# A change to a kernel

A Trainium2 kernel in raw Bass. Each change is traced through the code before it is run; then its result is given, and at the end why.

## The inputs

From the reference program:

~~~python
kernel_name = 'mk_cond_seq_d4_seqx_r4_95fc21'
~~~

The reference program's inputs, by name, type and shape:

~~~text
x: float32 [8, 512, 256]
itok_B_34_63: int32 [8]
fside_Bx16xSxS_0: float32 [8, 16, 512, 512]
itok_B_0_15: int32 [8]
condB_theta: float32 [8]
condB_phi: float32 [8]
mask_Bx1xSxS_bk0: bool [8, 1, 512, 512]
L0_cond_W_ada: float32 [256, 512]
L0_cond_b_ada: float32 [512]
L0_cond_Wq: float32 [256, 256]
L0_cond_bq: float32 [256]
L0_cond_Wk: float32 [256, 256]
L0_cond_bk: float32 [256]
L0_cond_Wv: float32 [256, 256]
L0_cond_bv: float32 [256]
L0_cond_Wo: float32 [256, 256]
L0_cond_bo: float32 [256]
L0_cond_W1: float32 [256, 1024]
L0_cond_b1: float32 [1024]
L0_cond_W2: float32 [1024, 256]
L0_cond_b2: float32 [256]
L0_cond_g2: float32 [256]
L0_cond_beta2: float32 [256]
L1_cond_down_W: float32 [64, 256]
L1_cond_down_b: float32 [64]
L1_cond_up_W: float32 [256, 64]
L1_cond_up_b: float32 [256]
L1_cond_expert_W: float32 [16, 64, 64]
L1_cond_expert_b: float32 [16, 64]
L1_cond_domain_emb: float32 [16, 64]
L1_cond_ln_gamma: float32 [256]
L1_cond_ln_beta: float32 [256]
L3_cond_down_W: float32 [64, 256]
L3_cond_down_b: float32 [64]
L3_cond_up_W: float32 [256, 64]
L3_cond_up_b: float32 [256]
L3_cond_expert_W: float32 [16, 64, 64]
L3_cond_expert_b: float32 [16, 64]
L3_cond_domain_emb: float32 [16, 64]
L3_cond_ln_gamma: float32 [256]
L3_cond_ln_beta: float32 [256]
~~~

## The kernel

This version passes the check below. Parts that the changes do not touch are left out, as marked.

~~~python
from contextlib import ExitStack
import numpy as np
import concourse.bass as bass
from concourse import mybir
F32 = mybir.dt.float32
BF16 = mybir.dt.bfloat16
F32R = mybir.dt.float32r
I32 = mybir.dt.int32
U8 = mybir.dt.uint8
ALU = mybir.AluOpType
ACT = mybir.ActivationFunctionType
P = 128
B, S, D, H, HD, F = 8, 512, 256, 16, 16, 1024
A, E = 64, 16
QT = S // P
DC = D // P
FC = F // P
# ... lines 18 to 22 left out
EPS = 1e-5
# ... lines 24 to 37 left out
] + [f"L{n}_cond_{w}" for n in (1, 3) for w in (
    "down_W", "down_b", "up_W", "up_b", "expert_W", "expert_b", "domain_emb", "ln_gamma", "ln_beta")]
BY_FEATURE = ("b_ada", "bq", "bk", "bo", "b1", "b2", "g2", "beta2")
# ... lines 41 to 47 stand in the diff
AT_PARTS = TOP - 45056
AT_Q, AT_K = AT_PARTS + 12288, AT_PARTS + 28672
SHARED = [
# ... lines 51 to 55 left out
HALVES = (slice(0, A), slice(A, P))
# ... lines 57 to 60 left out
        self.sem, self.per, self.ahead = sem, per, ahead
# ... lines 62 to 68 left out
        bias=d["fside_Bx16xSxS_0"].rearrange("b h (t p) k -> p (b h) t k", p=P),
# ... lines 70 to 76 left out
    def sb(name, shape, dt=F32):
        return ctx.enter_context(nc.sbuf_tensor(name, shape, dt))
    def sem(name):
        return ctx.enter_context(nc.semaphore(name))
# ... lines 81 to 83 left out
    tok, dom = toks[:, 0], toks[:, 1]
# ... lines 85 to 102 left out
    def link(ins):
        n[0] += 1
        ins.then_inc(dve_step, 1)
        dve.wait_ge(dve_step, n[0])
# ... lines 107 to 160 left out
    return dict(load=load, load_weights=load_weights, angles=angles, domains=domains, rotations=rotations, modulation=modulation,
                sines_of=sines_of, modulate=modulate)
# ... lines 163 to 188 left out
FIRST_F = 2
FIRST_T = [use[:2] for use in LAST].index(("T", 1))
def keep_busy(pe, bank, w, times):
    for _ in range(times):
        pe.matmul(bank[:, 0:w.shape[-1]], w[:, 0:P], w, start=True, stop=True)
# ... lines 194 to 206 left out
        def sb(name, shape, dt=F32):
            return ctx.enter_context(nc.sbuf_tensor(name, shape, dt))
        def ps(name):
            return ctx.enter_context(nc.psum_tensor(name, [P, 512], F32))
        def sem(name):
            return ctx.enter_context(nc.semaphore(name))
# ... lines 213 to 217 left out
        mv = sb("mv", [P, QT, 2])
        std = sb("std", [P, QT])
        rstd = sb("rstd", [P, QT])
# ... lines 221 to 230 left out
        bias = k["big"]
# ... lines 232 to 247 left out
        stat_done = Count(sem("stat_done"), 1, 1)
# ... lines 249 to 601 left out
            def link(ins):
                links[0] += 1
                ins.then_inc(dve_link, 1)
                dve.wait_ge(dve_link, links[0])
# ... lines 606 to 617 left out
            def take_turned(b, n):
                h, t = n // QT, n % QT
                dve.wait_ge(turned.sem, turned.at(b, n + 1))
                dve.wait_ge(weighed.sem, weighed.at(b, h // G - (h % G == 0)))
                dve.tensor_copy(pt[:, pt_slot(h), :, t * P:(t + 1) * P],
                                t_bank[n % 2][:, :].rearrange("p (c q) -> p c q", c=QT)).then_inc(evac[1].sem, 1)
# ... lines 624 to 748 left out
            dve.tensor_copy(ident_bf[:], k["ident"][:]).then_inc(ident_bf_made, 1)
# ... lines 750 to 775 left out
            def take_turned(b, n):
                h, t = n // QT, n % QT
                act.wait_ge(turned.sem, turned.at(b, n + 1))
                act.wait_ge(weighed.sem, weighed.at(b, h // G - (h % G == 0)))
                act.copy(pt[:, pt_slot(h), :, t * P:(t + 1) * P],
                         t_bank[n % 2][:, :].rearrange("p (c q) -> p c q", c=QT)).then_inc(evac[0].sem, 1)
# ... lines 782 to 861 left out
            def link(b, ins):
                links[0] += 1
                ins.then_inc(pool_link, 1)
                pool.wait_ge(pool_link, links[0] if isinstance(b, int) else (b - 1) * per_link + links[0])
# ... lines 866 to 1009 left out
    w2 = big[:, 1].rearrange("p i (f n) -> p (i f) n", n=D)
    return w2, big[:, 2, 0:DC]
def network_block(nc, d, v, k, x1_dram):
    with ExitStack() as ctx:
        def sb(name, shape, dt=F32):
            return ctx.enter_context(nc.sbuf_tensor(name, shape, dt))
        def sem(name):
            return ctx.enter_context(nc.semaphore(name))
        w1h, w1l = k["w1h"], k["w1l"]
        w2h, w2l = (k[n] for n in ("w2h", "w2l"))
        uw = sb("uw", [P, 3, D])
        up_b = sb("up_b", [P, 2, DC, B])
        turn = sb("turn", [P, 3, DC, B])
        turn_part = sb("turn_part", [P, DC, B])
        _, x1t = raw_views(k["big"])
        x1r = sb("x1r", [P, DC, S])
        x2 = sb("x2", [P, DC, S])
        x4 = sb("x4", [P, DC, S])
        xh = sb("xh", [P, 3, QT, D])
        feat, hh, hl = k["xt"], k["xth"], k["xtl"]
        NGT = 4
        g = k["big"][:, 0]
        gh, gl = (sb(n, [P, FC, S], F32R) for n in ("gh", "gl"))
        hid = sb("hid", [P, S])
        x3 = k["big"][:, 1].rearrange("p (l c) s -> p l c s", l=2)
        res = nc.alloc_sbuf_tensor_at("res", [P, QT, D], F32, offset=AT_Q + 8192)
        stats = sb("stats3", [P, 3, QT, 6])
        mv = sb("mv3", [P, 3, QT, 2])
        std = sb("std3", [P, 3, QT])
        rstd = sb("rstd3", [P, 3, QT])
        eps = sb("eps3", [P, 1])
        bank = [ctx.enter_context(nc.psum_tensor(f"bank{i}", [P, 512], F32)) for i in range(8)]
        def count(name, per, made=0):
            return Count(sem(name), per, -made)
        def wait(eng, signal, j, n):
            value = signal.at(j, n)
            if value > 0:
                eng.wait_ge(signal.sem, value)
        x1t_in = Count(k["x1t_in"], 16, -16)
        x1r_in, stored = count("x1r_in", 16), count("stored", 16)
        to_t = [count(f"to_t{i}", 1, made=int(i == 0)) for i in range(3)]
        bn_done = [count(f"bn_done{i}", 1, made=int(i == 0)) for i in range(3)]
        stat_done = [count(f"stat_done{i}", 1, made=int(i == 0)) for i in range(3)]
        std_done = [count("std_done0", 1, made=1)]
        shifted = [None] + [count(f"shifted{i}", 1) for i in (1, 2)]
        rstd_done = [count(f"rstd_done{i}", 1, made=int(i == 0)) for i in range(3)]
        norm_done = [count(f"norm_done{i}", 1, made=int(i == 0)) for i in range(3)]
        to_f = [count(f"to_f{i}", 1, made=int(i == 0)) for i in range(2)]
        feat_done = [count(f"feat_done{i}", DC, made=DC * int(i == 0)) for i in range(2)]
        hh_done, hl_done = count("hh_done", DC, made=DC), count("hl_done", DC, made=DC)
        w1_done = count("w1_done", FC, made=FIRST_F)
        g_done, gh_done, gl_done = count("g_done", FC, made=FIRST_F), count("gh_done", FC), count("gl_done", FC)
        w2_done = count("w2_done", DC)
        x2_done = count("x2_done", DC)
        turn_made = sem("turn_made")
        x4_done = count("x4_done", DC)
        down_done = [count(f"down_done{i}", 1) for i in range(2)]
        gelu_done = count("gelu_done", 1)
        composed, uw_done = sem("composed"), sem("uw_done")
        bias_composed, bias_made = sem("bias_composed"), sem("bias_made")
        up_done = [count(f"up_done{i}", 1) for i in range(2)]
        x3_done = [count(f"x3_done{i}", DC) for i in range(2)]
        scaled, out_made = count("scaled", 1), count("out_made", 1)
        eps_set, half_set = sem("eps_set"), sem("half_set")
# ... lines 1074 to 1093 stand in the diff
            return 2 * l + h + 1
        dve_apart = sem("dve_apart3")
        pool_apart = sem("pool_apart3")
        sp_apart = sem("sp_apart3")
        assert nc.sbuf_bytes_remaining >= TOP - AT_PARTS
# ... lines 1099 to 1105 stand in the diff
        def on(j, lag):
            return not isinstance(j, int) or 0 <= j - lag < B
        def features(tokens, i):
            return tokens.rearrange("p (f c) -> p c f", c=DC) if i == 2 else tokens.rearrange("p (c f) -> p c f", c=DC)
        def halves(tokens):
            return tokens.rearrange("p (c f) -> p c f", c=DC)
        @block.sync
        def _(sp):
# ... lines 1114 to 1120 left out
            def store(j):
                wait(sp, out_made, j, 1)
                apart(sp, sp_apart)
                sp.dma_start(v["out"][:, bass.ds(j, 1)].rearrange("p o t k -> p (o t) k"), res[:]
                             ).then_inc(stored.sem, 16)
# ... lines 1126 to 1133 left out
            for j in range(0, 3):
                iteration(j)
            for j in range(3, B - 2):
# ... lines 1137 to 1150 stand in the diff
            T_BANK = (6, 2, 4)
            def to_tokens(j, i, src, ready):
                wait(pe, ready, j, ready.per)
                if i == 0:
# ... lines 1155 to 1164 stand in the diff
                    for c in range(DC):
                        at = (t % 2) * D + c * P
                        last = pe.transpose(bank[T_BANK[i] + t // 2][:, at:at + P], src[:, c, t * P:(t + 1) * P],
                                            ident[:])
                last.then_inc(to_t[i].sem, 1)
            def to_features(j, i):
                wait(pe, norm_done[i], j, 1)
                if i == 0:
                    wait(pe, x4_done, j - 3, DC)
# ... lines 1174 to 1177 left out
                last.then_inc(to_f[i].sem, 1)
# ... lines 1179 to 1230 left out
            def compose(places):
                for at, j, l in places:
                    pe.matmul(bank[at][HALVES[l], 0:D], k["expert_w"][HALVES[l], j], k["up_w"][HALVES[l], l],
                              start=True, stop=True, tile_position=(A * l, A * l)).then_inc(composed, 1)
# ... lines 1235 to 1246 left out
            def iteration(j):
                if on(j, 2):
                    to_tokens(j - 2, 1, x3[:, 0], x3_done[0])
                for n in range(2 * FC):
# ... lines 1251 to 1258 left out
                    if n == TOKENS_AT and j == 1:
                        compose_biases()
                    if n == TO_ROTATE_AT and on(j, 2):
# ... lines 1262 to 1339 stand in the diff
            def gelu_high(j, f):
                wait(dve, g_done, j, f + 1)
                if f == 0:
                    wait(dve, w2_done, j - 1, DC)
                wait(dve, gl_done, j - 1, f + 1)
                dve.tensor_copy(gh[:, f], g[:, f % NGT]).then_inc(gh_done.sem, 1)
# ... lines 1346 to 1348 left out
            def turn_coefficients():
                cos, sin = k["rot"][:, 0], k["rot"][:, 1]
                gamma, beta = k["gamma_f"], k["beta_f"]
# ... lines 1352 to 1359 left out
            def take_turned(j):
                wait(dve, feat_done[1], j, DC)
                for c in range(DC):
                    dve.scalar_tensor_tensor(x4[:, c], bank[3 - c][:, :], turn[:, 1, c, j:j + 1], feat[:, c], ALU.mult, ALU.add
                                             ).then_inc(x4_done.sem, 1)
# ... lines 1365 to 1376 left out
            def take_up(j, l, at=None):
                at = (4, 6)[l] if at is None else at
                for c in range(DC):
                    add(up_done[l], j, 1, at + c, c, up_b[:, l, :, j], (x2, x4)[l], x3[:, l],
                        x3_done[l])
            def take_network(j, c):
                if c == 0:
                    wait(dve, x1r_in, j, 16)
                    wait(dve, x3_done[0], j - 1, DC)
                add(w2_done, j, c + 1, c, c, k["b2"], x1r, x2, x2_done)
            def tile(i, t):
                return bank[(6, 2, 4)[i] + t // 2][:, (t % 2) * D:(t % 2 + 1) * D]
# ... lines 1389 to 1413 left out
            def iteration(j):
                if on(j, 2):
                    statistics(j - 2, 1)
                for n in range(2 * FC):
# ... lines 1418 to 1427 left out
                    for m, i in ((3, 1), (4, 2), (NORMALISE3_AT, 0)):
                        if n == m and on(j, NORM_LAG[i]):
# ... lines 1430 to 1445 stand in the diff
            dve.memset(eps[:], EPS).then_inc(eps_set, 1)
            dve.memset(minus_half[:], -0.5).then_inc(half_set, 1)
            for j in range(0, 3):
# ... lines 1449 to 1472 stand in the diff
                for t in range(ET):
                    last = dve.bn_stats(end_stats[:, l, ET * h + t], bank[END_B[h]][:, t * D:(t + 1) * D])
# ... lines 1475 to 1478 left out
                dve.tensor_scalar(end_std[:, l, ET * h:ET * (h + 1)], end_mv[:, l, ET * h:ET * (h + 1), 1], EPS, None, ALU.add
                                  ).then_inc(end_shifted, 1)
            def last_normalise(h):
                dve.wait_ge(end_root, nth(0, h))
                for t in range(ET):
                    last = dve.tensor_scalar(end_xh[0][:, ET * h + t], bank[END_B[h]][:, t * D:(t + 1) * D],
# ... lines 1485 to 1490 stand in the diff
                    last = dve.scalar_tensor_tensor(features(end_xh[1][:, n], 2), halves(bank[END_B[h]][:, t * D:(t + 1) * D]),
                                                    end_mv[:, 1, n, 0:1], features(k["gamma"], 2), ALU.subtract, ALU.mult)
                link(last)
            def last_output(h):
                dve.wait_ge(end_root, nth(1, h))
                for t in range(ET):
                    n = ET * h + t
# ... lines 1498 to 1529 stand in the diff
            def gelu(j, f):
                wait(act, w1_done, j, f + 1)
                if f >= NGT:
                    wait(act, gl_done, j, f - NGT + 1)
                    wait(act, gh_done, j, f - NGT + 1)
                else:
                    wait(act, gl_done, j - 1, f + NGT + 1)
                act.activation(g[:, f % NGT], bank[f % 2][:, :], ACT.Gelu_apprx_sigmoid, bias=k["b1"][:, f:f + 1]
                               ).then_inc(g_done.sem, 1)
            def hidden(places, rows, at):
                for j, l in places:
                    wait(act, down_done[l], j, 1)
                act.activation(hid[rows], bank[at][rows, :], ACT.Gelu, bias=k["down_b"][rows, 0:1]).then_inc(gelu_done.sem, 1)
            def take_composed(n, made, at, slot, rows):
                act.wait_ge(composed, made)
# ... lines 1545 to 1551 left out
            def network_input(j):
                wait(act, to_f[0], j, 1)
                wait(act, x4_done, j - 3, DC)
                for dst, done in ((hh, hh_done), (feat, feat_done[0])):
                    for c in range(DC):
                        act.activation(dst[:, c], bank[2 + c][:, :], ACT.Identity, bias=k["beta2"][:, c:c + 1],
                                       scale=k["g2"][:, c:c + 1]).then_inc(done.sem, 1)
            def rotation_input(j):
                wait(act, to_f[1], j, 1)
                act.wait_ge(turn_made, 2)
                wait(act, hl_done, j + 2, DC)
                for c in range(DC):
                    act.activation(feat[:, c], bank[2 + c][:, :], ACT.Identity, bias=turn[:, 2, c, j:j + 1],
                                   scale=turn[:, 0, c, j:j + 1]).then_inc(feat_done[1].sem, 1)
            def iteration(j):
                for n in range(2 * FC):
                    if n < FC and on(j, 0) and (j > 0 or n >= FIRST_F):
                        gelu(j, n)
                    if n == DEVIATION3_AT and on(j, -1):
                        deviation(j + 1, 0)
                    if n == TO_ROTATE_AT and on(j, 2):
# ... lines 1573 to 1584 stand in the diff
            act.wait_ge(k["late_in"], 16)
            for j in range(0, 3):
# ... lines 1587 to 1620 stand in the diff
                wait(pool, gh_done, j, f + 1)
                if f == 0:
                    wait(pool, w2_done, j - 1, DC)
                pool.tensor_tensor(gl[:, f], g[:, f % NGT], gh[:, f], ALU.subtract).then_inc(gl_done.sem, 1)
            def network_low(j):
                for c in range(DC):
                    wait(pool, feat_done[0], j, c + 1)
                    pool.tensor_tensor(hl[:, c], feat[:, c], hh[:, c], ALU.subtract).then_inc(hl_done.sem, 1)
            def inverse_root(j, i):
                wait(pool, shifted[i], j, 1)
                pool.tensor_tensor(rstd[:, i], std[:, i], minus_half[:], ALU.pow).then_inc(rstd_done[i].sem, 1)
            def output(j):
                scale(j)
                shift(j)
            def scale(j):
                wait(pool, norm_done[2], j, 1)
                wait(pool, stored, j - 1, 16)
                pool.tensor_tensor(res[:], xh[:, 2], k["gamma"][:, None, :].to_broadcast([P, QT, D]), ALU.mult
                                   ).then_inc(scaled.sem, 1)
            def shift(j):
                wait(pool, scaled, j, 1)
                pool.tensor_tensor(res[:], res[:], k["beta"][:, None, :].to_broadcast([P, QT, D]), ALU.add
                                   ).then_inc(out_made.sem, 1)
            def iteration(j):
                for n in range(2 * FC):
                    if n < FC and on(j, 0):
                        gelu_low(j, n)
                    for i in (1, 2):
                        if n == INVERSE_AT[i] and on(j, NORM_LAG[i]):
# ... lines 1650 to 1681 stand in the diff
    pieces_dram = nc.dram_tensor("pieces_dram", [2, DC, NP8, P, S], BF16, kind="Internal").ap()
    with ExitStack() as ctx:
        def sb(name, shape, dt=F32):
            return ctx.enter_context(nc.sbuf_tensor(name, shape, dt))
        k = dict(
            ident=sb("ident", [P, P]),
            vecs=sb("vecs", [P, 61]), toks=sb("toks", [P, 2, B], I32),
            big=sb("big", [P, NB, QT, S]),
            late=sb("late", [P, LATE_WIDTH]),
# ... lines 1691 to 1701 left out
        for n, shape, dt, at in SHARED:
# ... lines 1703 to 1705 left out
        at = 0
# ... lines 1707 to 1716 left out
def kernel(**inputs):
# ... lines 1718 to 1720 left out
    arrays = {}
# ... lines 1722 to 1725 left out
        elif name in ("L0_cond_Wq", "L0_cond_Wk", "L0_cond_bq", "L0_cond_bk"):
# ... lines 1727 to 1730 left out
        arrays[name] = np.ascontiguousarray(a)
# ... lines 1732 to 1734 left out
    arrays["ident"] = np.eye(P, dtype=np.float32)
    place = np.arange(P) % 2
    pairs = np.stack([place == 0, place == 1], 1).astype(np.float32)
# ... lines 1738 to 1744 stand in the diff
    late += [np.tile(arrays.pop("L3_cond_ln_" + w).reshape(1, D), (P, 1)) for w in ("gamma", "beta")]
    late += [arrays.pop("L1_cond_ln_" + w).reshape(P, DC) for w in ("gamma", "beta")]
    arrays["late"] = np.ascontiguousarray(np.concatenate(late, 1))
# ... lines 1748 to 1751 left out
    arrays["vecs"] = np.concatenate(
        [np.tile(angles, (P, 1)), freq.astype(np.float32).reshape(P, 1), pairs]
        + [arrays.pop("L0_cond_" + w) for w in VECTORS], 1)
    toks = [arrays.pop(n).reshape(1, 1, B) for n in ("itok_B_34_63", "itok_B_0_15")]
    arrays["toks"] = np.ascontiguousarray(np.tile(np.concatenate(toks, 1), (P, 1, 1)).astype(np.int32))
# ... lines 1757 to 1762 left out
~~~

## The check

Each version is built for the chip and then run in the instruction-level simulator with its race detector on. The run must end, and the outputs must be finite and agree with the reference within bounds. A version can fail by a data race, a semaphore race, a deadlock, NaN or inf, wrong values, a read of memory that it has not written, or a refusal by the build. The simulator fills memory that was never written with NaN and refuses most reads of bytes that still belong to an earlier tile.

## Change 1, to the kernel above

~~~diff
--- before.py
+++ after.py
@@ -41,7 +41,7 @@
 VECTORS = ("b_ada", "bq", "bk", "bo")
 VECS = dict(arg=slice(0, 48), freq=slice(48, 49), pairs=slice(49, 51), b_ada=slice(51, 55), bq=slice(55, 57),
             bk=slice(57, 59), bo=slice(59, 61))
-LATE = dict(b1=[FC], b2=[DC], g2=[DC], beta2=[DC], down_w=[2, DC, A], down_b=[1], up_w=[2, D], up_b=[2, DC],
+LATE = dict(b1=[FC], b2=[DC], g2=[DC], beta2=[DC], down_w=[2, DC, A], down_b=[1], down_b3=[1], up_w=[2, D], up_b=[2, DC],
             gamma=[D], beta=[D], gamma_f=[DC], beta_f=[DC])
 LATE_WIDTH = sum(int(np.prod(shape)) for shape in LATE.values())
 TOP = 229344
@@ -1074,20 +1074,24 @@
         minus_half = sb("minus_half3", [P, QT])
         w2_in = k["w2_in"]
         EH, ET = S // 2, QT // 2
-        end_hid = hid[:], g[:, 2]
+        near_x4, near_feat = sb("near_x4", [P, DC, S]), sb("near_feat", [P, DC, S])
+        near_stats, near_mv = sb("near_stats", [P, 2, QT, 6]), sb("near_mv", [P, 2, QT, 2])
+        near_std, near_rstd = sb("near_std", [P, 2, QT]), sb("near_rstd", [P, 2, QT])
+        near_res = feat.rearrange("p c (u d) -> p (c u) d", d=D)
+        near_gelu, near_shift = sem("near_gelu"), sem("near_shift")
+        end_x2 = sb("end_x2", [P, DC, S])
+        end_hid = sb("end_hid", [P, S])
         end_feat, end_x4 = g[:, 0:DC], k["big"][:, 2, 0:DC]
         end_x3 = k["big"][:, 3].rearrange("p (l c) s -> p l c s", l=2)
         end_xh = (xh[:, 0], k["big"][:, 2, DC:2 * DC].rearrange("p i (u d) -> p (i u) d", d=D))
         end_res = x3[:, 0].rearrange("p c (u d) -> p (c u) d", d=D)
         end_stats, end_mv = sb("end_stats", [P, 2, QT, 6]), sb("end_mv", [P, 2, QT, 2])
         end_std, end_rstd = sb("end_std", [P, 2, QT]), sb("end_rstd", [P, 2, QT])
-        end_down, end_gelu, end_up, end_sum, end_tok, \
-            end_shifted, end_root, end_norm = (sem("end_" + n) for n in (
-                "down", "gelu", "up", "sum", "tok", "shifted", "root",
-                "norm"))
-        end_back, end_feats, end_x4_done, end_out, end_stored, end_step = (
-            sem("end_" + n) for n in ("back", "feats", "x4", "out", "stored", "step"))
-        END_A, END_B = (6, 7), (0, 1)
+        end_down, end_gelu, end_up, end_sum, end_tok, end_shifted, end_root, end_norm = (sem("end_" + n) for n in (
+            "down", "gelu", "up", "sum", "tok", "shifted", "root", "norm"))
+        end_x2_done, end_back, end_feats, end_x4_done, end_w2, end_out, end_stored, end_step = (sem("end_" + n) for n in (
+            "x2", "back", "feats", "x4", "w2", "out", "stored", "step"))
+        END_A, END_B = (2, 0), (3, 1)
         def cols(h):
             return slice(h * EH, (h + 1) * EH)
         def nth(l, h):
@@ -1099,7 +1103,6 @@
         block = ctx.enter_context(nc.Block())
         TOKENS_AT, STATISTICS3_AT, NORMALISE3_AT, DEVIATION3_AT, INPUT_AT = 3, 5, 8, 8, 12
         TO_ROTATE_AT, COMPOSE_AT, DOWN_AT, UP_AT = 6, 10, 11, 13
-        LAST_COMPOSE_AT, LAST_DOWN_AT, LAST_UP_AT, LAST_TOKENS_AT = 9, 9, 11, 13
         TURN_AT, OUTPUT_AT = 7, 12
         NORM_LAG = (-1, 2, 3)
         INVERSE_AT = (None, 1, 2)
@@ -1137,14 +1140,14 @@
                 iteration(j)
             for j in range(B - 2, B + 2):
                 iteration(j)
+            wait(sp, out_made, B - 2, 1)
+            sp.dma_start(v["out"][:, B - 2], near_res).then_inc(end_stored, 16)
             for h in range(2):
                 sp.wait_ge(end_out, h + 1)
                 sp.dma_start(v["out"][:, B - 1, ET * h:ET * (h + 1)], end_res[:, ET * h:ET * (h + 1)]
                              ).then_inc(end_stored, 16)
-                if h == 0:
-                    store(B - 2)
-            wait(sp, stored, B - 2, 16)
-            sp.wait_ge(end_stored, 32)
+            wait(sp, stored, B - 3, 16)
+            sp.wait_ge(end_stored, 48)
         @block.tensor
         def _(pe):
             ident = k["ident"]
@@ -1155,10 +1158,6 @@
                     wait(pe, x3_done[1], j - 4, DC)
                 elif i == 1:
                     wait(pe, feat_done[0], j + 2, DC)
-                    if j == B - 2:
-                        pe.wait_ge(uw_done, B + 1)
-                elif j == B - 2:
-                    wait(pe, norm_done[2], j - 1, 1)
                 else:
                     wait(pe, x3_done[0], j + 1, DC)
                 for t in range(QT):
@@ -1262,78 +1261,181 @@
                         to_features(j - 2, 1)
                     if n == INPUT_AT and on(j, -1):
                         to_features(j + 1, 0)
-                    if n == (LAST_COMPOSE_AT if j == B - 1 else COMPOSE_AT) and on(j, 1):
+                    if n == COMPOSE_AT and on(j, 1):
                         if j == 1:
                             pe.wait_ge(bias_made, 1)
                         wait(pe, norm_done[2], j - 3, 1)
                         compose([(4, j - (1 + l), l) for l in range(2) if on(j, 1 + l)])
-                    if n == LAST_COMPOSE_AT and j == B - 1:
-                        wait(pe, x4_done, j - 2, DC)
-                        compose([(2, j, 0), (2, j - 1, 1), (3, j, 1)])
-                    if n == (LAST_DOWN_AT if j == B - 1 else DOWN_AT) and on(j, 1):
+                    if n == DOWN_AT and on(j, 1):
                         down([(j - (1 + l), l, 6) for l in range(2) if on(j, 1 + l)])
-                    if n == (LAST_UP_AT if j == B - 1 else UP_AT) and on(j, 1):
+                    if n == UP_AT and on(j, 1):
                         up(j - 1, [(j - (1 + l), l, 4 + 2 * l) for l in range(2) if on(j, 1 + l)])
-                    if n == LAST_TOKENS_AT and j == B - 1:
-                        to_tokens(j - 1, 1, x3[:, 0], x3_done[0])
             pe.wait_ge(k["w1_made"], 2)
             for j in range(0, 3):
                 iteration(j)
             for j in range(3, B - 1):
                 iteration(j)
-            iteration(B - 1)
-            y, z = B - 2, B - 1
+            w, y, z = B - 3, B - 2, B - 1
+            def last_compose():
+                wait(pe, x3_done[0], w, DC)
+                for at, j, l, rows in ((slice(0, D), y, 0, 0), (slice(0, D), w, 1, 1), (slice(D, 2 * D), y, 1, 0),
+                                       (slice(D, 2 * D), z, 1, 1)):
+                    pe.matmul(bank[4][HALVES[rows], at], k["expert_w"][HALVES[l], j], k["up_w"][HALVES[l], l],
+                              start=True, stop=True, tile_position=(A * l, A * rows)).then_inc(composed, 1)
+                pe.matmul(bank[5][HALVES[0], 0:D], k["expert_w"][HALVES[0], z], k["up_w"][HALVES[0], 0],
+                          start=True, stop=True, tile_position=(0, 0)).then_inc(composed, 1)
+            def near_down0():
+                wait(pe, x2_done, y, DC)
+                wait(pe, x3_done[1], w - 1, DC)
+                for c in range(DC):
+                    last = pe.matmul(bank[6][HALVES[0], :], k["down_w"][:, 0, c], x2[:, c, :], start=(c == 0),
+                                     stop=(c == DC - 1), tile_position=(0, 0))
+                last.then_inc(down_done[0].sem, 1)
+            def near_up0():
+                pe.wait_ge(near_gelu, 1)
+                pe.wait_ge(uw_done, B - 1)
+                for c in range(DC):
+                    last = pe.matmul(bank[6 + c][:, :], uw[HALVES[0], 0, c * P:(c + 1) * P], hid[HALVES[0], :],
+                                     start=True, stop=True, tile_position=(0, 0))
+                last.then_inc(up_done[0].sem, 1)
+            def near_tokens(l):
+                wait(pe, x3_done[l], y, DC)
+                for t in range(QT):
+                    for c in range(DC):
+                        at = (t % 2) * D + c * P
+                        last = pe.transpose(bank[6 + t // 2][:, at:at + P], x3[:, 0, c, t * P:(t + 1) * P], ident[:])
+                last.then_inc(to_t[1 + l].sem, 1)
+            def near_features():
+                wait(pe, norm_done[1], y, 1)
+                for c in range(DC):
+                    for t in range(QT):
+                        last = pe.transpose(bank[6 + c][:, t * P:(t + 1) * P], xh[:, 0, t, c:D:DC], ident[:])
+                last.then_inc(to_f[1].sem, 1)
+            def down_of_two():
+                wait(pe, x4_done, y, DC)
+                for c in range(DC):
+                    for x, rows in ((x4, 1), (near_x4, 0)):
+                        last = pe.matmul(bank[2][HALVES[rows], :], k["down_w"][:, 1, c], x[:, c, :], start=(c == 0),
+                                         stop=(c == DC - 1), tile_position=(0, A * rows))
+                        if c == DC - 1:
+                            last.then_inc(down_done[1].sem, 1)
+            def up_of_two():
+                wait(pe, gelu_done, y, 1)
+                pe.wait_ge(uw_done, B)
+                for c in range(DC):
+                    for at, slot, rows in ((2, 0, 1), (6, 1, 0)):
+                        last = pe.matmul(bank[at + c][:, :], uw[HALVES[rows], slot, c * P:(c + 1) * P], hid[HALVES[rows], :],
+                                         start=True, stop=True, tile_position=(A * rows, 0))
+                        if c == DC - 1:
+                            last.then_inc(up_done[1].sem, 1)
+            def tokens_of_w():
+                wait(pe, x3_done[1], w, DC)
+                wait(pe, norm_done[2], w - 1, 1)
+                for t in range(QT):
+                    for c in range(DC):
+                        at = (t % 2) * D + c * P
+                        last = pe.transpose(bank[4 + t // 2][:, at:at + P], x3[:, 1, c, t * P:(t + 1) * P], ident[:])
+                last.then_inc(to_t[2].sem, 1)
+            def last_second(h, q):
+                c = q // 4
+                parts = [(w, f, gh) for f in range(FC) for w in (w2h, w2l)] + [(w2h, f, gl) for f in range(FC)]
+                if q % 4 == 0:
+                    if h == 0:
+                        wait(pe, g_done, z, FC - 1 + c)
+                    else:
+                        pe.wait_ge(end_x2_done, c + 1)
+                size = len(parts) // 4
+                for m in range(q % 4 * size, (q % 4 + 1) * size):
+                    w, f, gx = parts[m]
+                    if h == c == 0 and w is not w2l:
+                        done = gh_done if gx is gh else gl_done
+                        wait(pe, done, z, f + 1)
+                    last = pe.matmul(bank[c][:, 0:EH], w[:, f, c * P:(c + 1) * P], gx[:, f, cols(h)], start=(m == 0),
+                                     stop=(m == len(parts) - 1))
+                if q % 4 == 3:
+                    last.then_inc(end_w2, 1)
             def last_down(l, h):
-                if l == 0:
-                    wait(pe, x2_done, z, DC)
-                else:
-                    pe.wait_ge(end_x4_done, DC * (h + 1))
-                for c in range(DC):
-                    last = pe.matmul(bank[END_A[h]][HALVES[l], 0:EH], k["down_w"][:, l, c], (x2, end_x4)[l][:, c, cols(h)],
+                for c in range(DC):
+                    if l == 0:
+                        pe.wait_ge(end_x2_done, DC + c + 1 if h else c + 1)
+                    else:
+                        pe.wait_ge(end_x4_done, DC * h + c + 1)
+                    last = pe.matmul(bank[END_A[h]][HALVES[l], 0:EH], k["down_w"][:, l, c], (end_x2, end_x4)[l][:, c, cols(h)],
                                      start=(c == 0), stop=(c == DC - 1), tile_position=(0, A * l))
                 last.then_inc(end_down, 1)
             def last_up(l, h):
                 pe.wait_ge(end_gelu, nth(l, h))
                 pe.wait_ge(uw_done, B + 1)
                 for c in range(DC):
-                    last = pe.matmul(bank[END_A[h]][:, c * EH:(c + 1) * EH], uw[HALVES[l], 1 + l, c * P:(c + 1) * P],
-                                     end_hid[l][HALVES[l], cols(h)], start=True, stop=True, tile_position=(A * l, 0))
-                last.then_inc(end_up, 1)
+                    pe.matmul(bank[END_A[h]][:, c * EH:(c + 1) * EH], uw[HALVES[l], 2 - l, c * P:(c + 1) * P],
+                              end_hid[HALVES[l], cols(h)], start=True, stop=True, tile_position=(A * l, 0)
+                              ).then_inc(end_up, 1)
             def last_tokens(l, h):
-                pe.wait_ge(end_sum, DC * nth(l, h))
-                if l == 0:
-                    wait(pe, x2_done, z, DC)
-                for t in range(ET):
-                    for c in range(DC):
+                for c in range(DC):
+                    pe.wait_ge(end_sum, DC * (nth(l, h) - 1) + c + 1)
+                    for t in range(ET):
                         tok = h * EH + t * P
                         last = pe.transpose(bank[END_B[h]][:, t * D + c * P:t * D + (c + 1) * P],
                                             end_x3[:, l, c, tok:tok + P], ident[:])
                 last.then_inc(end_tok, 1)
             def last_features(h):
-                pe.wait_ge(end_norm, nth(0, h))
+                pe.wait_ge(end_norm, h + 1)
                 for c in range(DC):
                     for t in range(ET):
                         last = pe.transpose(bank[END_A[h]][:, c * EH + t * P:c * EH + (t + 1) * P],
                                             end_xh[0][:, ET * h + t, c:D:DC], ident[:])
                 last.then_inc(end_back, 1)
+            last_compose()
+            to_tokens(w, 1, x3[:, 0], x3_done[0])
+            first_layer(z, 0)
+            pe.wait_ge(uw_done, B + 1)
+            to_tokens(w - 1, 2, x3[:, 1], x3_done[1])
+            near_down0()
+            first_layer(z, 1)
+            near_up0()
+            first_layer(z, 2)
+            near_tokens(0)
+            first_layer(z, 3)
+            to_features(w, 1)
+            first_layer(z, 4)
+            first_layer(z, 5)
+            first_layer(z, 6)
+            near_features()
+            first_layer(z, 7)
+            last_second(0, 0)
+            last_second(0, 1)
+            down_of_two()
+            last_second(0, 2)
+            last_second(0, 3)
+            up_of_two()
+            last_second(0, 4)
+            last_second(0, 5)
+            last_second(0, 6)
+            last_second(0, 7)
+            tokens_of_w()
+            last_second(1, 0)
+            near_tokens(1)
             last_down(0, 0)
+            last_second(1, 1)
+            last_up(0, 0)
+            last_second(1, 2)
+            last_second(1, 3)
+            last_tokens(0, 0)
+            for q in range(4, 8):
+                last_second(1, q)
+            last_features(0)
             last_down(0, 1)
-            to_features(y, 1)
-            to_tokens(y - 1, 2, x3[:, 1], x3_done[1])
-            last_up(0, 0)
+            last_down(1, 0)
             last_up(0, 1)
-            last_tokens(0, 0)
             last_tokens(0, 1)
-            down([(y, 1, 2)])
-            last_features(0)
+            last_up(1, 0)
+            last_tokens(1, 0)
+            wait(pe, norm_done[2], w, 1)
+            keep_busy(pe, bank[5], w2h[:, 0], 6)
             last_features(1)
-            up(z, [(y, 1, 2)], slot=1)
-            last_down(1, 0)
+            keep_busy(pe, bank[5], w2h[:, 0], 4)
             last_down(1, 1)
-            to_tokens(y, 2, x3[:, 1], x3_done[1])
-            last_up(1, 0)
             last_up(1, 1)
-            last_tokens(1, 0)
             last_tokens(1, 1)
         @block.vector
         def _(dve):
@@ -1430,16 +1532,11 @@
                             normalise(j - NORM_LAG[i], i)
                     if n == TURN_AT and on(j, 2):
                         take_turned(j - 2)
-                    if n == LAST_TOKENS_AT and j == B - 1:
-                        take_up(j - 1, 0)
-                        take_network(j, 0)
-                        take_up(j - 2, 1)
-                        statistics(j - 1, 1)
-                if on(j, 1) and j < B - 1:
+                if on(j, 1):
                     take_up(j - 1, 0)
-                if on(j, 0) and j < B - 1:
+                if on(j, 0):
                     take_network(j, 0)
-                if on(j, 2) and j < B - 1:
+                if on(j, 2):
                     take_up(j - 2, 1)
                 if on(j, 0):
                     take_network(j, 1)
@@ -1449,24 +1546,58 @@
                 iteration(j)
             for j in range(3, B - 1):
                 iteration(j)
-            iteration(B - 1)
-            y, z = B - 2, B - 1
+            w, y, z = B - 3, B - 2, B - 1
             steps = [0]
             def link(ins):
                 steps[0] += 1
                 ins.then_inc(end_step, 1)
                 dve.wait_ge(end_step, steps[0])
-            def last_turned(h):
-                dve.wait_ge(end_feats, DC * (h + 1))
-                for c in range(DC):
-                    dve.scalar_tensor_tensor(end_x4[:, c, cols(h)], bank[END_A[h]][:, (1 - c) * EH:(2 - c) * EH],
-                                             turn[:, 1, c, z:z + 1], end_feat[:, c, cols(h)], ALU.mult, ALU.add
-                                             ).then_inc(end_x4_done, 1)
+            def near_take(l):
+                wait(dve, up_done[l], y, 1)
+                for c in range(DC):
+                    dve.scalar_tensor_tensor(x3[:, 0, c], bank[6 + c][:, :], up_b[:, l, c, y:y + 1], (x2, near_x4)[l][:, c],
+                                             ALU.add, ALU.add).then_inc(x3_done[l].sem, 1)
+            def near_tile(t):
+                return bank[6 + t // 2][:, (t % 2) * D:(t % 2 + 1) * D]
+            def near_statistics(l):
+                wait(dve, to_t[1 + l], y, 1)
+                for t in range(QT):
+                    last = dve.bn_stats(near_stats[:, l, t], near_tile(t))
+                link(last)
+                for t in range(QT):
+                    last = dve.bn_aggr(near_mv[:, l, t], near_stats[:, l, t])
+                link(last)
+                dve.tensor_scalar(near_std[:, l], near_mv[:, l, :, 1], EPS, None, ALU.add).then_inc(shifted[1 + l].sem, 1)
+            def near_normalise():
+                wait(dve, rstd_done[1], y, 1)
+                for t in range(QT):
+                    last = dve.tensor_scalar(xh[:, 0, t], near_tile(t), near_mv[:, 0, t, 0:1], near_rstd[:, 0, t:t + 1],
+                                             ALU.subtract, ALU.mult)
+                last.then_inc(norm_done[1].sem, 1)
+            def near_turned():
+                wait(dve, feat_done[1], y, DC)
+                for c in range(DC):
+                    dve.scalar_tensor_tensor(near_x4[:, c], bank[7 - c][:, :], turn[:, 1, c, y:y + 1], near_feat[:, c],
+                                             ALU.mult, ALU.add).then_inc(x4_done.sem, 1)
+            def near_shifts():
+                wait(dve, rstd_done[2], y, 1)
+                dve.scalar_tensor_tensor(near_std[:, 1], near_mv[:, 1, :, 0], -1.0, near_rstd[:, 1], ALU.mult, ALU.mult
+                                         ).then_inc(near_shift, 1)
+            def shifts_of_w():
+                wait(dve, rstd_done[2], w, 1)
+                dve.scalar_tensor_tensor(std[:, 2], mv[:, 2, :, 0], -1.0, rstd[:, 2], ALU.mult, ALU.mult
+                                         ).then_inc(near_shift, 1)
+            def last_network(h, c):
+                dve.wait_ge(end_w2, DC * h + c + 1)
+                if h == c == 0:
+                    wait(dve, x1r_in, z, 16)
+                dve.scalar_tensor_tensor(end_x2[:, c, cols(h)], bank[c][:, 0:EH], k["b2"][:, c:c + 1], x1r[:, c, cols(h)],
+                                         ALU.add, ALU.add).then_inc(end_x2_done, 1)
             def last_take(l, h):
-                dve.wait_ge(end_up, nth(l, h))
+                dve.wait_ge(end_up, DC * nth(l, h))
                 for c in range(DC):
                     dve.scalar_tensor_tensor(end_x3[:, l, c, cols(h)], bank[END_A[h]][:, c * EH:(c + 1) * EH],
-                                             up_b[:, l, c, z:z + 1], (x2, end_x4)[l][:, c, cols(h)], ALU.add, ALU.add
+                                             up_b[:, l, c, z:z + 1], (end_x2, end_x4)[l][:, c, cols(h)], ALU.add, ALU.add
                                              ).then_inc(end_sum, 1)
             def last_statistics(l, h):
                 dve.wait_ge(end_tok, nth(l, h))
@@ -1485,6 +1616,12 @@
                                              end_mv[:, 0, ET * h + t, 0:1], end_rstd[:, 0, ET * h + t:ET * h + t + 1],
                                              ALU.subtract, ALU.mult)
                 last.then_inc(end_norm, 1)
+            def last_turned(h):
+                dve.wait_ge(end_feats, DC * (h + 1))
+                for c in range(DC):
+                    dve.scalar_tensor_tensor(end_x4[:, c, cols(h)], bank[END_A[h]][:, (1 - c) * EH:(2 - c) * EH],
+                                             turn[:, 1, c, z:z + 1], end_feat[:, c, cols(h)], ALU.mult, ALU.add
+                                             ).then_inc(end_x4_done, 1)
             def last_scale(h):
                 for t in range(ET):
                     n = ET * h + t
@@ -1498,32 +1635,48 @@
                     last = dve.scalar_tensor_tensor(end_res[:, n], end_xh[1][:, n], end_rstd[:, 1, n:n + 1], k["beta"],
                                                     ALU.mult, ALU.add)
                 last.then_inc(end_out, 1)
-            def shift_of_last():
-                wait(dve, rstd_done[2], y, 1)
-                dve.scalar_tensor_tensor(std[:, 2], mv[:, 2, :, 0], -1.0, rstd[:, 2], ALU.mult, ALU.mult
-                                         ).then_inc(stat_done[2].sem, 1)
-            normalise(y, 1)
-            statistics(y - 1, 2)
-            take_turned(y)
+            statistics(w, 1)
+            statistics(w - 1, 2)
+            normalise(w, 1)
+            gelu_high(z, 0)
+            near_take(0)
+            gelu_high(z, 1)
+            gelu_high(z, 2)
+            near_statistics(0)
+            gelu_high(z, 3)
+            near_normalise()
+            gelu_high(z, 4)
+            take_turned(w)
+            gelu_high(z, 5)
+            gelu_high(z, 6)
+            near_turned()
+            gelu_high(z, 7)
+            normalise(w - 1, 2)
+            last_network(0, 0)
+            take_up(w, 1, at=2)
+            near_take(1)
+            last_network(0, 1)
+            statistics(w, 2)
             last_take(0, 0)
+            near_statistics(1)
+            last_statistics(0, 0)
+            shifts_of_w()
+            last_network(1, 0)
+            near_shifts()
+            last_normalise(0)
+            last_network(1, 1)
+            last_turned(0)
             last_take(0, 1)
-            last_statistics(0, 0)
             last_statistics(0, 1)
-            normalise(y - 1, 2)
-            last_normalise(0)
+            last_take(1, 0)
             last_normalise(1)
-            take_up(y, 1, at=2)
-            last_turned(0)
+            last_statistics(1, 0)
             last_turned(1)
-            statistics(y, 2)
-            shift_of_last()
-            last_take(1, 0)
+            last_scale(0)
             last_take(1, 1)
-            last_statistics(1, 0)
+            last_output(0)
             last_statistics(1, 1)
-            last_scale(0)
             last_scale(1)
-            last_output(0)
             last_output(1)
         @block.scalar
         def _(act):
@@ -1573,12 +1726,9 @@
                         rotation_input(j - 2)
                     if n == INPUT_AT and on(j, -1):
                         network_input(j + 1)
-                    if n == (LAST_COMPOSE_AT if j == B - 1 else COMPOSE_AT) and on(j, 1):
+                    if n == COMPOSE_AT and on(j, 1):
                         take_composed(j, 2 * j - 1, 4, 0, HALVES[0] if j == 1 else slice(0, P))
-                    if n == LAST_COMPOSE_AT and j == B - 1:
-                        take_composed(B, 2 * B - 1, 2, 1, slice(0, P))
-                        take_composed(B + 1, 2 * B, 3, 2, HALVES[1])
-                    if n == (LAST_DOWN_AT if j == B - 1 else DOWN_AT) and on(j, 1):
+                    if n == DOWN_AT and on(j, 1):
                         places = [(j - (1 + l), l) for l in range(2) if on(j, 1 + l)]
                         hidden(places, HALVES[0] if j == 1 else slice(0, P), 6)
             act.wait_ge(eps_set, 1)
@@ -1587,34 +1737,67 @@
                 iteration(j)
             for j in range(3, B - 1):
                 iteration(j)
-            iteration(B - 1)
-            y, z = B - 2, B - 1
+            w, y, z = B - 3, B - 2, B - 1
+            def last_composed(slot, made, rows, source):
+                act.wait_ge(composed, made)
+                act.copy(uw[rows, slot], source[rows]).then_inc(uw_done, 1)
+            def near_hidden0():
+                wait(act, down_done[0], y, 1)
+                act.activation(hid[HALVES[0]], bank[6][HALVES[0], :], ACT.Gelu, bias=k["down_b"][HALVES[0], 0:1]
+                               ).then_inc(near_gelu, 1)
+            def near_rotation_input():
+                wait(act, to_f[1], y, 1)
+                for c in range(DC):
+                    act.activation(near_feat[:, c], bank[6 + c][:, :], ACT.Identity, bias=turn[:, 2, c, y:y + 1],
+                                   scale=turn[:, 0, c, y:y + 1]).then_inc(feat_done[1].sem, 1)
+            def hidden_of_two():
+                wait(act, down_done[1], y, 1)
+                act.activation(hid[:], bank[2][:, :], ACT.Gelu, bias=k["down_b3"][:, 0:1]).then_inc(gelu_done.sem, 1)
             def last_hidden(l, h):
                 act.wait_ge(end_down, nth(l, h))
                 rows = HALVES[l]
-                act.activation(end_hid[l][rows, cols(h)], bank[END_A[h]][rows, 0:EH], ACT.Gelu, bias=k["down_b"][rows, 0:1]
+                act.activation(end_hid[rows, cols(h)], bank[END_A[h]][rows, 0:EH], ACT.Gelu, bias=k["down_b"][rows, 0:1]
                                ).then_inc(end_gelu, 1)
             def last_rotation_input(h):
                 act.wait_ge(end_back, h + 1)
                 for c in range(DC):
                     act.activation(end_feat[:, c, cols(h)], bank[END_A[h]][:, c * EH:(c + 1) * EH], ACT.Identity,
                                    bias=turn[:, 2, c, z:z + 1], scale=turn[:, 0, c, z:z + 1]).then_inc(end_feats, 1)
-            def normalise_before_last():
-                wait(act, stat_done[2], z, 1)
-                wait(act, scaled, y - 1, 1)
+            def normalise_w():
+                act.wait_ge(near_shift, 1)
+                wait(act, scaled, w - 1, 1)
                 for t in range(QT):
                     last = act.activation(features(xh[:, 2, t], 2), halves(bank[4 + t // 2][:, (t % 2) * D:(t % 2 + 1) * D]), ACT.Identity,
                                           bias=std[:, 2, t:t + 1], scale=rstd[:, 2, t:t + 1])
                 last.then_inc(norm_done[2].sem, 1)
+            def near_normalise():
+                act.wait_ge(near_shift, 2)
+                for t in range(QT):
+                    last = act.activation(features(xh[:, 1, t], 2), halves(bank[6 + t // 2][:, (t % 2) * D:(t % 2 + 1) * D]), ACT.Identity,
+                                          bias=near_std[:, 1, t:t + 1], scale=near_rstd[:, 1, t:t + 1])
+                last.then_inc(norm_done[2].sem, 1)
+            for l in range(2):
+                wait(act, up_done[l], w - l, 1)
+            last_composed(0, 2 * B - 3, slice(0, P), bank[4][:, 0:D])
+            last_composed(1, 2 * B - 1, slice(0, P), bank[4][:, D:2 * D])
+            last_composed(2, 2 * B, HALVES[0], bank[5][:, 0:D])
+            near_hidden0()
+            for f in range(4):
+                gelu(z, f)
+            rotation_input(w)
+            for f in range(4, 7):
+                gelu(z, f)
+            near_rotation_input()
+            gelu(z, 7)
+            hidden_of_two()
             last_hidden(0, 0)
+            normalise_w()
+            near_normalise()
+            last_rotation_input(0)
             last_hidden(0, 1)
-            rotation_input(y)
-            hidden([(y, 1)], HALVES[1], 2)
-            last_rotation_input(0)
+            last_hidden(1, 0)
             last_rotation_input(1)
-            last_hidden(1, 0)
             last_hidden(1, 1)
-            normalise_before_last()
         @block.gpsimd
         def _(pool):
             def gelu_low(j, f):
@@ -1650,32 +1833,47 @@
                             inverse_root(j - NORM_LAG[i], i)
                     if n == INPUT_AT and on(j, -1):
                         network_low(j + 1)
-                    if n == LAST_TOKENS_AT and j == B - 1:
-                        inverse_root(j - 1, 1)
-                        output(j - 3)
-                    if n == OUTPUT_AT and on(j, 3) and j < B - 1:
+                    if n == OUTPUT_AT and on(j, 3):
                         output(j - 3)
             pool.wait_ge(half_set, 1)
             for j in range(0, 3):
                 iteration(j)
             for j in range(3, B - 1):
                 iteration(j)
-            iteration(B - 1)
-            y, z = B - 2, B - 1
+            w, y, z = B - 3, B - 2, B - 1
             def last_root(l, h):
                 pool.wait_ge(end_shifted, nth(l, h))
                 tiles = slice(ET * h, ET * (h + 1))
                 pool.tensor_tensor(end_rstd[:, l, tiles], end_std[:, l, tiles], minus_half[:, 0:ET], ALU.pow
                                    ).then_inc(end_root, 1)
-            inverse_root(y - 1, 2)
+            def near_inverse_root(l):
+                wait(pool, shifted[1 + l], y, 1)
+                pool.tensor_tensor(near_rstd[:, l], near_std[:, l], minus_half[:], ALU.pow).then_inc(rstd_done[1 + l].sem, 1)
+            def near_scale():
+                wait(pool, norm_done[2], y, 1)
+                pool.tensor_tensor(near_res, xh[:, 1], k["gamma"][:, None, :].to_broadcast([P, QT, D]), ALU.mult
+                                   ).then_inc(scaled.sem, 1)
+            def near_output():
+                wait(pool, scaled, y, 1)
+                pool.tensor_tensor(near_res, near_res, k["beta"][:, None, :].to_broadcast([P, QT, D]), ALU.add
+                                   ).then_inc(out_made.sem, 1)
+            inverse_root(w, 1)
+            inverse_root(w - 1, 2)
+            for f in range(3):
+                gelu_low(z, f)
+            near_inverse_root(0)
+            for f in range(3, FC):
+                gelu_low(z, f)
+            output(w - 1)
+            inverse_root(w, 2)
+            near_inverse_root(1)
             last_root(0, 0)
+            output(w)
+            near_scale()
             last_root(0, 1)
-            output(y - 1)
-            inverse_root(y, 2)
-            scale(y)
+            near_output()
             last_root(1, 0)
             last_root(1, 1)
-            shift(y)
 def build(nc, d):
     v = load_layouts(d)
     x1_dram = nc.dram_tensor("x1_dram", [B, P, DC, S], F32, kind="Internal").ap()
@@ -1738,7 +1936,8 @@
     late = [arrays.pop("L0_cond_" + w) for w in BY_FEATURE[len(VECTORS):]]
     late += [arrays.pop("L1_cond_down_W").reshape(DC, P, A).transpose(1, 0, 2).reshape(P, -1)]
     late += [arrays.pop("L3_cond_down_W").reshape(P, -1)]
-    late += [np.concatenate([arrays.pop(f"L{n}_cond_down_b") for n in (1, 3)]).reshape(P, 1)]
+    down_b = [arrays.pop(f"L{n}_cond_down_b") for n in (1, 3)]
+    late += [np.concatenate(down_b).reshape(P, 1), np.tile(down_b[1], 2).reshape(P, 1)]
     up3 = arrays.pop("L3_cond_up_W").reshape(A, P, DC).transpose(0, 2, 1).reshape(A, D)
     late += [np.tile(w, (2, 1)) for w in (arrays.pop("L1_cond_up_W"), up3)]
     late += [arrays.pop("L1_cond_up_b"), arrays.pop("L3_cond_up_b").reshape(P, DC)]
~~~

### Trace

1. Hunks in order.
   - LATE gains `down_b3`, one column.
   - The setup adds `near_*` tiles, `near_gelu`, `near_shift`, own `end_x2` and `end_hid`, and sets `END_A = (2, 0)`, `END_B = (3, 1)`.
   - The LAST_*_AT constants go.
   - Sync stores `near_res` and waits `end_stored` 48.
   - PE loses `iteration(B - 1)` and gets a hand-ordered tail over banks 0 to 7, touching `composed`, `down_done`, `up_done`, `to_t`, `to_f`, `end_w2`, `end_up`, `end_x2_done` and `end_x4_done`.
   - DVE, Act and Pool get matching tails.
   - The host adds `np.tile(down_b[1], 2)`.

2. Late layout. The dict places `down_b3=[1]` after `down_b`, and the host list appends the second [P,1] in the same place. The column holds L3's bias on both halves, which suits `hidden_of_two`, where both halves of `hid` are layer 1. Closed.

3. Space. Growth is three 4096 B tiles, 2048 B for `end_hid`, and under 1 KiB of small ones. The total rests on left-out allocations, so no sum can be formed.

4. Compose counts, with B = 8, w = 5, y = 6, z = 7. Iterations 1 to 6 give 1 + 2·5 = 11 increments of `composed`; `last_compose` adds 5, reaching 16. Act waits 13, 15 and 16, for slots 0, 1 and 2. `uw_done` goes 6, 7, 8, 9, and the PE waits B-1 = 7, B = 8, B+1 = 9. Slot use agrees: `uw[HALVES[l], 2 - l]` takes slot 2 low half for z layer 0 and slot 1 high half for z layer 1. The numbers are right.

5. Is bank 4 safe during these copies? The first two matmuls write `bank[4]` columns 0:256 on both halves, and Act then passes `act.wait_ge(composed, 13)` and runs `act.copy` from `bank[4][:, 0:D]`. The PE issues the third and fourth matmuls into `bank[4]` columns 256:512 with no wait between. The same quadrants of one bank may thus be read by ScalarE and written by TensorE together. The Trainium skill's PSUM page says a collision goes by bank and quadrant, not address, so disjoint columns do not help. The bytes are disjoint, so this counts only where the detector tracks banks. It stays open as a possible conflict.

6. Near path. `near_down0` waits `x3_done[1]` of element 4, which frees banks 6 and 7; `near_hidden0` signals `near_gelu`; `near_up0` writes 6 and 7; `near_take(0)` waits `up_done[0]` for y. It overwrites `x3[:, 0]`, whose reader `to_tokens(w, 1, ...)` precedes `near_up0` on the PE, and matmuls complete in order. `near_normalise` overwrites `xh[:, 0]` after `to_t[1]` for y, later than the read in `to_features(z, 0)`. These close.

7. Pair steps. `down_of_two` increments `down_done[1]` for w, then y, and `hidden_of_two` waits for y, so bank 2 is fully written. Hidden increments 1 to 6 come from iterations; this is the seventh, matching `wait(pe, gelu_done, y, 1)`. In `up_of_two` the w increment follows bank 3 and the y increment follows bank 7, so `take_up(w, 1, at=2)` and `near_take(1)` read finished banks.

8. Could the tails deadlock? Pool's `near_inverse_root(0)` stands after three `gelu_low` calls; it needs `near_statistics(0)`, which needs `near_tokens(0)` after `first_layer(z, 2)`, which needs only early gelus. `gelu(z, 6)` needs gl of f = 3, after that root. Act's `rotation_input(w)` follows four gelus and needs `to_features(w, 1)` after `first_layer(z, 3)`. `near_turned` precedes `gelu_high(z, 7)` and needs `near_features`, issued after `first_layer(z, 6)`. No cycle appears; `first_layer` itself is left out.

9. Second layer tail. `parts` has 24 entries, 6 per quarter. `last_network` gives `end_x2_done` 1, 2, 3, 4 in the order (0,0), (0,1), (1,0), (1,1). `last_second(1, 0)` waits 1 before reusing bank 0; `q` = 4 waits 2 for bank 1. `last_down(0, 1)` waits 3 then 4 before bank 0. Its first matmul needs only count 3, and count 3 is the read of bank 0; the pending read is of bank 1, so nothing collides.

10. The same per-chunk pattern for layer 1: `pe.wait_ge(end_x4_done, DC * h + c + 1)`. Before, it was `DC * (h + 1)`, the full pair. For h = 0, c = 0 the wait is now 1. `last_turned(0)` issues two DVE instructions reading `bank[END_A[h]][:, (1 - c) * EH:(2 - c) * EH]`: c = 0 reads bank 2 columns 256:512 and raises the count to 1; c = 1 reads bank 2 columns 0:256 on all partitions and raises it to 2.
    At count 1 the PE may start the c = 0 matmul of `last_down(1, 0)`, which writes `bank[2][64:128, 0:256]`. These are exactly bytes that the c = 1 read still needs.

11. Does another wait order that read first? PE order before `last_down(1, 0)` is `last_features(0)` and `last_down(0, 1)`, whose wait is `end_x2_done` 3 and 4. In DVE order `last_network(1, 1)` comes before `last_turned(0)`, so count 4 says nothing about the turned reads. No other wait lies between. The write against the c = 1 read is unordered. For h = 1 the wait is 3, and bank 0 has the same fault.

12. Is the matching change in `last_tokens` a fault too? It waits per `c` on `end_sum` but writes `END_B`, while `last_take` reads `END_A`: for h = 0, banks 3 and 2; for h = 1, banks 1 and 0. That one closes.

13. Norm and store chain. `norm_done[2]` rises by DVE for element 4, then Act for w and y, chained through `near_shift` 1 and 2. `near_res` aliases `feat`, whose last reader `take_turned(w)` comes earlier on DVE than `near_shifts`, so `near_scale` is ordered. `end_stored` sums to 48 from three stores.

14. Weighing. The overlap of step 10 is on identical bytes with no ordering edge, independent of bank tracking. Step 5 would come earlier, as a bank conflict of the same class. Values may well be right on a lucky schedule, but the forecast is that the race detector reports unordered PSUM accesses.

Verdict before the run: it fails with a data race (chance of passing: 6 in 100).

### Result

The version failed with a data race.

~~~text
PsumBankConflict: PSUM bank conflict (core 0): PE WRITE(bank4) and the earlier PE WRITE(bank4) both use PSUM bank 4, partitions 0-31, and nothing orders them: the earlier instruction is PE instruction #4958 and engine PE is only synchronized with PE instructions through #4944. PSUM collision: two Tensor Engine matmuls from different row tiles (stationary operands at SBUF partitions 0 and 64, tiling mode 64x64) write the same PSUM bank quadrant (partitions 0-63 and 0-63) without ordering. The PE array runs different row tiles of one tiling mode concurrently; on trn2 this is NRT error 1004 (PSUM_COLLISION) at 4 or more fp32 columns per matmul and silently wrong sums at 1-2 columns.
Prior Instruction I-9059 :  PE Matmult wait:S[x3_done0]>=12 out=[dt.float32@bank4_set:[[512, 64], [1, 256]]] in=[dt.float32@late_set+272:[[1304, 64], [1, 256]], dt.float32@expert_set+396:[[528, 64], [1, 64]]] start_tensor_calc=True stop_tensor_calc=True tile_size=(64, 64) tile_position=(0, 0)  update:S[composed]++1
Current Instruction I-9061 :  PE Matmult out=[dt.float32@bank4_set+256:[[512, 64], [1, 256]]] in=[dt.float32@late_set+83984:[[1304, 64], [1, 256]], dt.float32@expert_set+34188:[[528, 64], [1, 64]]] start_tensor_calc=True stop_tensor_calc=True tile_size=(64, 64) tile_position=(64, 0)  update:S[composed]++1
~~~

## Trying a fix

The message names two PE writes to bank 4, partitions 0-63, from tile positions (0, 0) and (64, 0). In `last_compose` these are the first tuple (`y`, layer 0, columns 0:256) and the third (`y`, layer 1, columns 256:512), which the change packed into one bank. Row tiles run concurrently, so disjoint columns give no protection. With nothing between these products to order them, each bank quadrant here needs a single row tile: bank 4 can take both layer-0 products in its low half, and bank 5 both layer-1 products of slot 1. ScalarE must also wait until bank 4 is finished, at composed 14, because its copy would otherwise meet the write in columns 256:512. The same kind of slip stands in `last_down(1, h)`: at its first count, the second `last_turned` read of `END_A[h]` is still pending.

~~~diff
--- before.py
+++ after.py
@@ -1279,10 +1279,9 @@
             def last_compose():
                 wait(pe, x3_done[0], w, DC)
-                for at, j, l, rows in ((slice(0, D), y, 0, 0), (slice(0, D), w, 1, 1), (slice(D, 2 * D), y, 1, 0),
-                                       (slice(D, 2 * D), z, 1, 1)):
-                    pe.matmul(bank[4][HALVES[rows], at], k["expert_w"][HALVES[l], j], k["up_w"][HALVES[l], l],
+                for at, part, j, l, rows in ((4, slice(0, D), y, 0, 0), (4, slice(0, D), w, 1, 1),
+                                             (4, slice(D, 2 * D), z, 0, 0), (5, slice(0, D), y, 1, 0),
+                                             (5, slice(0, D), z, 1, 1)):
+                    pe.matmul(bank[at][HALVES[rows], part], k["expert_w"][HALVES[l], j], k["up_w"][HALVES[l], l],
                               start=True, stop=True, tile_position=(A * l, A * rows)).then_inc(composed, 1)
-                pe.matmul(bank[5][HALVES[0], 0:D], k["expert_w"][HALVES[0], z], k["up_w"][HALVES[0], 0],
-                          start=True, stop=True, tile_position=(0, 0)).then_inc(composed, 1)
             def near_down0():
                 wait(pe, x2_done, y, DC)
@@ -1360,5 +1359,5 @@
                         pe.wait_ge(end_x2_done, DC + c + 1 if h else c + 1)
                     else:
-                        pe.wait_ge(end_x4_done, DC * h + c + 1)
+                        pe.wait_ge(end_x4_done, DC * (h + 1))
                     last = pe.matmul(bank[END_A[h]][HALVES[l], 0:EH], k["down_w"][:, l, c], (end_x2, end_x4)[l][:, c, cols(h)],
                                      start=(c == 0), stop=(c == DC - 1), tile_position=(0, A * l))
@@ -1779,7 +1778,7 @@
             for l in range(2):
                 wait(act, up_done[l], w - l, 1)
-            last_composed(0, 2 * B - 3, slice(0, P), bank[4][:, 0:D])
-            last_composed(1, 2 * B - 1, slice(0, P), bank[4][:, D:2 * D])
-            last_composed(2, 2 * B, HALVES[0], bank[5][:, 0:D])
+            last_composed(0, 2 * B - 2, slice(0, P), bank[4][:, 0:D])
+            last_composed(1, 2 * B, slice(0, P), bank[5][:, 0:D])
+            last_composed(2, 2 * B, HALVES[0], bank[4][:, D:2 * D])
             near_hidden0()
             for f in range(4):
~~~

Each quadrant of banks 4 and 5 now has one row tile, and ScalarE reads each bank only after its last product: 14 for bank 4, 16 for bank 5. `composed` still ends at 16 and `uw_done` at 9, with unchanged slot contents. Waiting for both turned chunks closes the later read-write race and adds no cycle, since DVE issues both without needing that PE work. No space is added. The remaining risk is a fault in the long tail that this early stop hid. Chance of passing: 82 in 100.

The patched version passed the check.

The pass bears out the regrouping in `last_compose`: each quadrant of banks 4 and 5 gets one row tile. It is a cure in the simulator, not run on a chip. The later `composed` counts and the wait of `DC * (h + 1)` were not tested alone, though the code supports both. Given up are the slot 0 copy's overlap with the third product, the slot 1 copy's overlap with the fifth (it waited for 15 and now waits for 16), and `last_down(1, h)` starting at its first chunk. The five products and their slots are kept.

## Why change 1 failed

The deciding rule is on the Trainium skill's PSUM page: two TensorE writes from different row tiles of one tiling mode collide in one bank and quadrant, and queue order does not separate them. The old `compose` also used two row tiles in bank 4, but `HALVES[l]` with `(A * l, A * l)` kept them in different quadrants.

The ScalarE and VectorE reads that the patch also orders come under that page's rule for two engines: a TensorE write must not meet their access in the same bank and quadrant, at whatever columns.

A chip would be harmed: the page gives error 1004 at 4 or more columns, and each product here writes 256.

The trace in hindsight. The outcome was reached by a wrong cause: steps 10 and 11 decided it, and two PE writes were never weighed against each other. Step 5 looked at those matmuls in bank 4 but only against Act's copy; step 14 ranked step 10 above it.

Step 8 is false in "`gelu(z, 6)` needs gl of f = 3, after that root": `f - NGT + 1` is 3, met by f = 0 to 2, all before the root. Its finding of no cycle stands.

The doubts of steps 5 and 10 are real by the code, but no run reported either. The patched version has neither: Act copies from bank 4 only from `composed` 14 on, and layer 1's down product waits for both turned chunks.

Steps 4, 7 and 8 lean on left-out `Count`, `take_composed` and `first_layer`.

To carry over. When small matmuls are packed into one PSUM bank, list each one's row tile and output quadrants, and require that two different row tiles of one tiling mode never write the same bank and quadrant without a wait or an explicit drain between them, even in disjoint columns.
